# A change to a kernel

A Trainium2 kernel in Tile for eight cores. Each change is traced through the code before it is run; then its result is given, and at the end why.

## The inputs

From the reference program:

~~~python
kernel_name = 'mk_flamingo_gated_d1_seqx_r8_c1f298'
~~~

The reference program's inputs, by name, type and shape, before any split over the cores:

~~~text
x: bfloat16 [32, 64, 256]
ctx_2048: bfloat16 [32, 64, 256]
g_xattn: bfloat16 [1]
g_ffn: bfloat16 [1]
L0_xattn_Wq: bfloat16 [256, 256]
L0_xattn_bq: bfloat16 [256]
L0_xattn_Wkv: bfloat16 [256, 512]
L0_xattn_bkv: bfloat16 [512]
L0_xattn_Wp: bfloat16 [256, 256]
L0_xattn_bp: bfloat16 [256]
L0_ffn_router_weight: bfloat16 [8, 256]
L0_ffn_gate_up_proj: bfloat16 [8, 352, 256]
L0_ffn_down_proj: bfloat16 [8, 256, 176]
L0_ffn_sh_gate_w: bfloat16 [704, 256]
L0_ffn_sh_up_w: bfloat16 [704, 256]
L0_ffn_sh_down_w: bfloat16 [256, 704]
L0_ffn_shared_gate_w: bfloat16 [1, 256]
~~~

## The kernel

This version passes the check below.

~~~python
import numpy as np
import concourse.bass as bass
from concourse import mybir
from concourse.kernels.custom_comms.mesh import tile_mesh_allgather_device, tile_mesh_alltoall_device
AF = mybir.ActivationFunctionType
ALU = mybir.AluOpType
AX = mybir.AxisListType
ENG = mybir.EngineType
F32 = mybir.dt.float32
F16 = mybir.dt.float16
BF = mybir.dt.bfloat16
GROUPS = [list(range(8))]
CORE = ("core_a", "core_b", "hbm")
MAGIC = 12582912.0
NT = 16
LEAD = 7
def input_shard_spec():
    return {
        "L0_xattn_Wq": (None, CORE),
        "L0_xattn_bq": (CORE,),
    }
def kernel(tc, ins, outs):
    nc = tc.nc
    x = ins["x"][:, :, :].rearrange("b s d -> (b s) d")
    ctx = ins["ctx_2048"][:, :, :].rearrange("b s d -> (b s) d")
    out = outs[0][:, :, :].rearrange("b s d -> (b s) d")
    Wq, bq = ins["L0_xattn_Wq"], ins["L0_xattn_bq"]
    Wkv, bkv = ins["L0_xattn_Wkv"], ins["L0_xattn_bkv"]
    Wp, bp = ins["L0_xattn_Wp"], ins["L0_xattn_bp"]
    rw, gup, dwn = ins["L0_ffn_router_weight"], ins["L0_ffn_gate_up_proj"], ins["L0_ffn_down_proj"]
    sg, su, sd = ins["L0_ffn_sh_gate_w"], ins["L0_ffn_sh_up_w"], ins["L0_ffn_sh_down_w"]
    sgw = ins["L0_ffn_shared_gate_w"]
    pid = nc.partition_id()
    cst_np = np.zeros((128, 291), np.float32)
    cst_np[:, 0:128] = np.eye(128)
    for h in range(2):
        for d in range(16):
            cst_np[h * 16 + d, 128 + h * 32 + d] = 1.0
            cst_np[h * 32 + d, 257 + h * 16 + d] = 1.0
        cst_np[64 + h * 32, 289 + h] = 1.0
    cst_np[64:, 256] = 255.0
    cst_d = nc.inline_tensor(cst_np, name="cst_c")
    ind_np = np.zeros((128, 2176), np.float16)
    for f in range(2112):
        ind_np[min(f // 176, 8), f] = 1.0
    ind_d = nc.inline_tensor(ind_np, name="ind_c")
    dd = nc.dram_tensor("down_cols", [256, 2176], BF)
    with (
        tc.sbuf_pool(name="const", bufs=1) as cp,
        tc.sbuf_pool(name="work", bufs=2) as wp,
        tc.sbuf_pool(name="epool", bufs=11) as ep,
        tc.psum_pool(name="ps1", bufs=2) as ps1,
        tc.psum_pool(name="ps2", bufs=3) as ps2,
        tc.psum_pool(name="ps3", bufs=1) as ps3,
    ):
        ctxT = cp.tile([128, 2, 2048], BF, name="ctxT")
        xT = cp.tile([128, 2, 2048], BF, name="xT")
        sqT = cp.tile([128, 2, 2048], BF, name="sqT")
        wkv = cp.tile([128, 2, 64], BF, name="wkv")
        bkv_s = cp.tile([128, 64], BF, name="bkv_s")
        wq = cp.tile([128, 2, 32], BF, name="wq")
        cst = cp.tile([128, 291], F32, name="cst")
        bqb = cp.tile([128, 32], BF, name="bqb")
        gts = cp.tile([128, 2], BF, name="gts")
        bpb = cp.tile([128, 256], BF, name="bpb")
        wps = cp.tile([128, 2, 256], BF, name="wps")
        rws = cp.tile([9, 256], BF, name="rws")
        xown = cp.tile([128, 2, 256], BF, name="xown")
        wgT = cp.tile([128, 2, 2112], BF, name="wgT")
        wuT = cp.tile([128, 2, 2112], BF, name="wuT")
        dT = cp.tile([128, 17, 256], BF, name="dT")
        ind = cp.tile([128, 17, 128], F16, name="ind")
        ident = cst[:, 0:128]
        nc.vector.memset(bkv_s[:], 0.0)
        def tr(eng, dst, src, r0, r1):
            eng.dma_start_transpose(out=dst[:, :, r0:r1], in_=src[r0:r1, :])
        tbl = cp.tile([1, 1], F32, name="tbl")
        tbl2 = cp.tile([1, 1], F32, name="tbl2")
        nc.vector.memset(tbl[:], 0.0)
        xh = cp.tile([128, 2, 256], BF, name="xh")
        tr(nc.sync, ctxT, ctx, 0, 512)
        with nc.allow_non_contiguous_dma(reason="column slices of the kv weights"):
            for p in range(2):
                nc.scalar.dma_start(
                    out=wkv[:, :, p * 32 : p * 32 + 32],
                    in_=Wkv[:, bass.ds(pid * 32 + p * 256, 32)].rearrange("(k p) n -> p k n", p=128),
                )
            nc.scalar.dma_start(
                out=bkv_s[0:1, :],
                in_=bkv[:].rearrange("(p n) -> p n", p=2)[:, bass.ds(pid * 32, 32)].unsqueeze(0),
            )
        nc.scalar.activation(tbl[:], tbl[:], AF.Sqrt)
        nc.gpsimd.dma_start(out=wq[:], in_=Wq[:, :].rearrange("(k p) n -> p k n", p=128))
        nc.gpsimd.dma_start(out=xh[:], in_=x[0:256, :].rearrange("(t p) d -> p t d", p=128))
        nc.gpsimd.dma_start(out=cst[:], in_=cst_d[:, :])
        nc.gpsimd.dma_start(out=bqb[:], in_=bq[:].partition_broadcast(128))
        tr(nc.sync, xT, x, 0, 256)
        tr(nc.sync, ctxT, ctx, 512, 1024)
        tr(nc.sync, ctxT, ctx, 1024, 1536)
        tr(nc.sync, ctxT, ctx, 1536, 2048)
        tr(nc.sync, xT, x, 256, 1024)
        tr(nc.sync, xT, x, 1024, 2048)
        nc.sync.dma_start(out=gts[:, 0:1], in_=ins["g_xattn"][:].partition_broadcast(128))
        nc.sync.dma_start(out=gts[:, 1:2], in_=ins["g_ffn"][:].partition_broadcast(128))
        nc.sync.dma_start(out=rws[0:8, :], in_=rw[:, :])
        nc.sync.dma_start(out=rws[8:9, :], in_=sgw[:, :])
        nc.sync.dma_start(out=bpb[:], in_=bp[:].partition_broadcast(128))
        nc.sync.dma_start(out=wps[:], in_=Wp[:, :].rearrange("(k p) n -> p k n", p=128))
        for g in range(2):
            nc.sync.dma_start(out=xown[:, g, :], in_=x[bass.ds(pid * 128 + g * 1024, 128), :])
        nc.sync.dma_start(
            out=dd[:, 0:1408].rearrange("h (e i) -> h e i", e=8), in_=dwn[:, :, :].rearrange("e h i -> h e i")
        )
        nc.sync.dma_start(out=dd[:, 1408:2112], in_=sd[:, :])
        nc.sync.dma_start(out=dd[:, 2112:2176], in_=sd[:, 0:64])
        for e in range(8):
            nc.sync.dma_start_transpose(out=wgT[:, :, e * 176 : (e + 1) * 176], in_=gup[e, 0:176, :])
            nc.sync.dma_start_transpose(out=wuT[:, :, e * 176 : (e + 1) * 176], in_=gup[e, 176:352, :])
        nc.sync.dma_start_transpose(out=wgT[:, :, 1408:2112], in_=sg[:, :])
        nc.sync.dma_start_transpose(out=wuT[:, :, 1408:2112], in_=su[:, :])
        nc.sync.dma_start_transpose(out=dT[:], in_=dd[:, :])
        nc.sync.dma_start(out=ind[:], in_=ind_d[:, :].rearrange("e (c r) -> e c r", r=128))
        zer = cp.tile([128, 512], BF, name="zer")
        nc.vector.memset(zer[:], 0.0)
        sel0 = cp.tile([128, 128], BF, name="sel0")
        nc.vector.memset(sel0[:], 0.0)
        nc.vector.memset(sel0[0:1, :], 1.0)
        ones32 = cp.tile([32, 128], F32, name="ones32")
        nc.vector.memset(ones32[:], 1.0)
        o256 = cp.tile([128, 128], BF, name="o256")
        nc.vector.memset(o256[:], 1.0 / 256.0)
        n1024 = cp.tile([128, 128], F16, name="n1024")
        nc.vector.memset(n1024[:], -1024.0)
        ident16 = cp.tile([128, 128], F16, name="ident16")
        one16 = cp.tile([128, 1], BF, name="one16")
        nc.vector.memset(one16[:], 1.0 / 256.0)
        mhalf = cp.tile([128, NT], F32, name="mhalf")
        nc.vector.memset(mhalf[:], -0.5)
        Kn = cp.tile([128, NT, 2, 64], BF, name="Kn")
        Qn = cp.tile([128, NT, 2, 64], BF, name="Qn")
        nc.gpsimd.memset(Kn[:, :, :, 50:64], 0.0)
        nc.gpsimd.memset(Kn[:, :, :, 48:50], 1.0)
        nc.gpsimd.memset(Qn[:, :, :, 48:64], 0.0)
        Vst = cp.tile([128, NT, 128], F16, name="Vst")
        nc.gpsimd.memset(Vst[:, :, 64:128], 1.0)
        for h in range(2):
            nc.gpsimd.memset(Vst[:, :, h * 32 + 16 : h * 32 + 32], 0.0)
        identb = cp.tile([128, 128], BF, name="identb")
        bq4 = cp.tile([128, 32], F32, name="bq4")
        wc = cp.tile([128, 2, 32], F32, name="wc")
        wch = cp.tile([128, 2, 2, 33], BF, name="wch")
        cms = cp.tile([128, 32], F32, name="cms")
        nc.vector.memset(wch[:, 0, :, 32:33], 1.0 / 256.0)
        nc.vector.memset(wch[:, 1, :, 32:33], 0.0)
        KT = cp.tile([128, 2048], BF, name="KT")
        ks = cp.tile([128, NT, 64], F32, name="ks")
        rs = cp.tile([128, NT], F32, name="rs")
        qs = cp.tile([128, NT, 34], F32, name="qs")
        QT = cp.tile([128, 36, 128], BF, name="QT")
        svc = cp.tile([128, 1], F32, name="svc")
        gat = cp.tile([128, 34], F32, name="gat")
        vsum = cp.tile([128, 64], F16, name="vsum")
        tg = cp.tile([128, 2], F32, name="tg")
        rwT = cp.tile([128, 2, 9], F32, name="rwT")
        osend = [cp.tile([128, 8, 18], F32, name=f"osend{g}") for g in range(2)]
        orecv = [cp.tile([128, 8, 18], F32, name=f"orecv{g}") for g in range(2)]
        def quant(src, dst, n, order, name, te):
            sh = [128, n, 2, 16]
            lo_at, hi2_at = (16, 32) if order == "k" else (32, 16)
            am, sc, ri = (cp.tile([128, n, 2], F32, name=f"{v}{name}") for v in ("am", "sc", "ri"))
            qi, qh = (cp.tile(sh, F32, name=f"{v}{name}") for v in ("qi", "qh"))
            nc.vector.tensor_reduce(am[:], src, AX.X, ALU.max, apply_absolute_value=True)
            yield
            nc.vector.tensor_scalar(sc[:], am[:], 1.0 / 127.0, 1e-8, ALU.mult, ALU.max)
            yield
            nc.vector.reciprocal(ri[:], sc[:])
            yield
            te.tensor_tensor(qi[:], src, ri[:].unsqueeze(3).to_broadcast(sh), ALU.mult)
            yield
            nc.vector.tensor_scalar(qi[:], qi[:], MAGIC, MAGIC + 127.0, ALU.add, ALU.min)
            yield
            nc.vector.tensor_scalar(qi[:], qi[:], MAGIC - 127.0, MAGIC, ALU.max, ALU.subtract)
            yield
            hi = dst[:, :, :, 0:16]
            scb = sc[:].unsqueeze(3).to_broadcast(sh)
            if te is nc.vector:
                nc.vector.tensor_tensor(hi, qi[:], scb, ALU.mult)
            te.tensor_tensor(qh[:], qi[:], scb, ALU.mult)
            yield
            if te is not nc.vector:
                nc.scalar.copy(hi, qh[:])
                yield
            te.tensor_tensor(dst[:, :, :, lo_at : lo_at + 16], qh[:], hi, ALU.subtract)
            nc.scalar.copy(dst[:, :, :, hi2_at : hi2_at + 16], hi)
            yield
        def run(*gens, steps=None):
            gens = list(gens)
            n = 0
            while gens and (steps is None or n < steps):
                for g in list(gens):
                    try:
                        next(g)
                    except StopIteration:
                        gens.remove(g)
                n += 1
        V = {}
        def k_proj(q):
            pool, tag = (ps1, "s1") if q < 2 else (ps2, "s2")
            kv = pool.tile([128, 4, 64], F32, tag=tag, name="kvp")
            for j in range(4):
                t = q * 4 + j
                for k in range(2):
                    nc.tensor.matmul(
                        kv[:, j, :], ctxT[:, k, t * 128 : (t + 1) * 128], wkv[:, k, :], start=(k == 0), stop=False
                    )
                nc.tensor.matmul(kv[:, j, :], sel0[:], bkv_s[:], start=False, stop=True)
            nc.scalar.copy(ks[:, q * 4 : q * 4 + 4, :], kv[:])
        def k_quant(q):
            src = ks[:, q * 4 : q * 4 + 4, 0:32].rearrange("p t (h d) -> p t h d", h=2)
            return quant(src, Kn[:, q * 4 : q * 4 + 4, :, :], 4, "k", f"k{q}", nc.vector)
        def k_trans(q):
            tp = ps2.tile([128, 512], BF, tag="s2", name="ktp")
            for j in range(4):
                nc.tensor.transpose(
                    tp[:, j * 128 : (j + 1) * 128], Kn[:, q * 4 + j, :, :].rearrange("p h c -> p (h c)"), identb[:]
                )
            nc.scalar.copy(KT[:, q * 512 : (q + 1) * 512], tp[:])
        def squares(t0, n):
            c = slice(t0 * 128, (t0 + n) * 128)
            if t0 == 2:
                nc.gpsimd.tensor_tensor(sqT[:, :, c], xT[:, :, c], xT[:, :, c], ALU.mult)
            else:
                nc.scalar.activation(sqT[:, :, c], xT[:, :, c], AF.Square)
        def q_proj(t0, n, j0=0, j1=None):
            j1 = n if j1 is None else j1
            if j0 == 0:
                V["qp"] = ps2.tile([128, n, 34], F32, tag="s2", name="qp")
            qp = V["qp"]
            for j in range(j0, j1):
                c = slice((t0 + j) * 128, (t0 + j + 1) * 128)
                for k in range(2):
                    for s in range(2):
                        nc.tensor.matmul(
                            qp[:, j, 0:33],
                            xT[:, k, c],
                            wch[:, s, k, :],
                            start=(k == 0 and s == 0),
                            stop=(k == 1 and s == 1),
                        )
            for j in range(j0, j1):
                c = slice((t0 + j) * 128, (t0 + j + 1) * 128)
                for k in range(2):
                    nc.tensor.matmul(qp[:, j, 33:34], sqT[:, k, c], one16[:], start=(k == 0), stop=(k == 1))
            if j1 == n:
                nc.scalar.copy(qs[:, t0 : t0 + n, :], qp[:])
        def q_norm(t0, n):
            te = nc.gpsimd
            sl = slice(t0, t0 + n)
            m2 = cp.tile([128, n], F32, name=f"m2{t0}")
            v = cp.tile([128, n], F32, name=f"v{t0}")
            mean = qs[:, sl, 32]
            te.tensor_tensor(m2[:], mean, mean, ALU.mult)
            te.tensor_tensor(v[:], qs[:, sl, 33], m2[:], ALU.subtract)
            te.tensor_scalar(v[:], v[:], 0.0, 1e-5, ALU.max, ALU.add)
            nc.scalar.activation(m2[:], v[:], AF.Sqrt)
            yield
            nc.vector.reciprocal(rs[:, sl], m2[:])
            q = cp.tile([128, n, 32], F32, name=f"qn{t0}")
            te.tensor_tensor(q[:], qs[:, sl, 0:32], rs[:, sl].unsqueeze(2).to_broadcast([128, n, 32]), ALU.mult)
            te.tensor_tensor(q[:], q[:], bq4[:].unsqueeze(1).to_broadcast([128, n, 32]), ALU.add)
            yield
            src = q[:].rearrange("p t (h d) -> p t h d", h=2)
            yield from quant(src, Qn[:, sl, :, :], n, "q", f"q{t0}", te)
        def q_stats():
            st = cp.tile([128, 2, 6], F32, name="qst")
            mv = cp.tile([128, 2, 2], F32, name="qmv")
            nc.vector.bn_stats(st[:, 0, :], xh[:, 0, :])
            yield
            nc.vector.bn_stats(st[:, 1, :], xh[:, 1, :])
            yield
            for j in range(2):
                nc.vector.bn_aggr(mv[:, j, :], st[:, j, :])
            yield
            ve = cp.tile([128, 2], F32, name="qve")
            nc.vector.tensor_scalar(ve[:], mv[:, :, 1], 1e-5, None, ALU.add)
            nc.gpsimd.tensor_tensor(rs[:, 0:2], ve[:], mhalf[:, 0:2], ALU.pow)
            yield
        def q_weights(cm):
            nc.vector.tensor_copy(cms[:], cm[:])
            yield
            nc.vector.tensor_tensor(wc[:], wq[:], cms[:].unsqueeze(1).to_broadcast([128, 2, 32]), ALU.subtract)
            yield
            nc.vector.tensor_scalar(wc[:], wc[:], 0.25, None, ALU.mult)
            yield
            nc.vector.tensor_copy(wch[:, 0, :, 0:32], wc[:])
            yield
            nc.vector.tensor_tensor(wch[:, 1, :, 0:32], wc[:], wch[:, 0, :, 0:32], ALU.subtract)
            yield
        def q_first():
            qp = ps2.tile([128, 2, 32], F32, tag="s2", name="qp0")
            for j in range(2):
                c = slice(j * 128, (j + 1) * 128)
                for k in range(2):
                    for w in range(2):
                        nc.tensor.matmul(
                            qp[:, j, :],
                            xT[:, k, c],
                            wch[:, w, k, 0:32],
                            start=(k == 0 and w == 0),
                            stop=(k == 1 and w == 1),
                        )
            q = cp.tile([128, 2, 32], F32, name="qn0")
            V["q0"] = (qp, q)
        def q_first_quant():
            qp, q = V["q0"]
            for j in range(2):
                nc.vector.scalar_tensor_tensor(q[:, j, :], qp[:, j, :], rs[:, j : j + 1], bq4[:], ALU.mult, ALU.add)
            yield
            src = q[:].rearrange("p t (h d) -> p t h d", h=2)
            yield from quant(src, Qn[:, 0:2, :, :], 2, "q", "q0", nc.vector)
        def q_trans(t0, n):
            tp = ps2.tile([128, n * 128], BF, tag="s2", name="qtp")
            for j in range(n):
                nc.tensor.transpose(
                    tp[:, j * 128 : (j + 1) * 128], Qn[:, t0 + j, :, :].rearrange("p h c -> p (h c)"), identb[:]
                )
            nc.scalar.copy(
                QT[:].rearrange("p (s two) q -> p s two q", two=2)[:, t0 : t0 + n, 1, :],
                tp[:].rearrange("p (s q) -> p s q", q=128),
            )
        def v_scale(part):
            if part == 0:
                V["vam"] = vam = cp.tile([128, 32], F32, name="vam")
                nc.vector.tensor_reduce(
                    vam[:], ks[:, :, 32:64].rearrange("p t c -> p c t"), AX.X, ALU.max, apply_absolute_value=True
                )
                return
            vam = V["vam"]
            vp = ps3.tile([128, 512], F32, tag="acc", name="vp")
            nc.tensor.transpose(vp[0:32, 0:128], vam[:], ident)
            V["vp"] = vp
        def v_scales():
            V["sv"] = sv = cp.tile([32, 1], F32, name="sv")
            rv = cp.tile([32, 1], F32, name="rv")
            V["dg"] = dg = cp.tile([32, 32], F32, name="dg")
            nc.vector.tensor_reduce(sv[:], V["vp"][0:32, 0:128], AX.X, ALU.max)
            yield
            nc.vector.tensor_scalar(sv[:], sv[:], 1.0 / 127.0, 1e-8, ALU.mult, ALU.max)
            yield
            nc.vector.reciprocal(rv[:], sv[:])
            yield
            nc.vector.tensor_scalar(dg[:], cst[0:32, 0:32], rv[:], None, ALU.mult)
            yield
        def v_bcast():
            vp2 = ps3.tile([128, 512], F32, tag="acc", name="vp2")
            nc.tensor.matmul(vp2[:, 0:32], ones32[:], V["dg"][:], start=True, stop=True)
            nc.tensor.matmul(vp2[:, 32:33], cst[0:32, 128:256], V["sv"][:], start=True, stop=True)
            V["rvb"] = rvb = cp.tile([128, 33], F32, name="rvb")
            nc.scalar.copy(rvb[:], vp2[:, 0:33])
        def v_scaled():
            rvb = V["rvb"]
            vq = cp.tile([128, NT, 32], F32, name="vq")
            nc.gpsimd.tensor_tensor(
                vq[:], ks[:, :, 32:64], rvb[:, 0:32].unsqueeze(1).to_broadcast([128, NT, 32]), ALU.mult
            )
            nc.gpsimd.tensor_tensor(svc[:, 0:1], rvb[:, 32:33], cst[:, 256:257], ALU.add)
            nc.gpsimd.tensor_tensor(gat[:], cst[:, 257:291], svc[:].to_broadcast([128, 34]), ALU.mult)
            V["vq"] = vq
        def v_round():
            vq = V["vq"]
            nc.vector.tensor_scalar(vq[:], vq[:], MAGIC, MAGIC + 127.0, ALU.add, ALU.min)
            yield
            for h in range(2):
                nc.vector.tensor_scalar(
                    Vst[:, :, h * 32 : h * 32 + 16],
                    vq[:, :, h * 16 : h * 16 + 16],
                    MAGIC - 127.0,
                    MAGIC,
                    ALU.max,
                    ALU.subtract,
                )
            yield
        def v_sum():
            vsp = ps3.tile([128, 512], F32, tag="acc", name="vsp")
            for t in range(NT):
                nc.tensor.matmul(vsp[:, 0:64], ident16[:], Vst[:, t, 0:64], start=(t == 0), stop=(t == NT - 1))
            nc.scalar.copy(vsum[:], vsp[:, 0:64])
        mp, nm, Et, Rt, acc, accs = {}, {}, {}, {}, {}, {}
        S1 = {}
        def scores(i):
            t, kc = i // 4, i % 4
            S1[i] = s = ps1.tile([128, 2, 512], F32, tag="s1", name="s1")
            for _ in range(1 if 8 <= i < 15 else 0):
                for h in range(2):
                    r = slice(64 * h, 64 * h + 64)
                    nc.tensor.matmul(s[:, h, :], zer[r, 0:128], zer[r, :], start=True, stop=True)
            for h in range(2):
                nc.tensor.matmul(
                    s[:, h, :],
                    QT[64 * h : 64 * h + 64, 2 * t + 1, :],
                    KT[64 * h : 64 * h + 64, kc * 512 : (kc + 1) * 512],
                    start=True,
                    stop=True,
                )
        def row_max(i):
            t, kc = i // 4, i % 4
            if kc == 0:
                mp[t] = wp.tile([128, 4, 2], F32, name="mp")
            nc.vector.tensor_reduce(mp[t][:, kc, :], S1[i][:], AX.X, ALU.max)
            if kc == 3:
                nm[t] = wp.tile([128, 2], F32, name="nm")
                nc.vector.tensor_reduce(nm[t][:], mp[t][:].rearrange("p k h -> p h k"), AX.X, ALU.max, negate=True)
        def neg_max(t):
            eng = nc.vector if t == NT - 1 else nc.gpsimd
            eng.tensor_copy(Qn[:, t, :, 48:49], nm[t][:].unsqueeze(2))
            eng.tensor_tensor(Qn[:, t, :, 49:50], nm[t][:].unsqueeze(2), Qn[:, t, :, 48:49], ALU.subtract)
        def q2_trans(t):
            n = 2 if 2 <= t < NT - 2 else 1
            if t < 2:
                tp = ps3.tile([128, 2, 128], BF, tag="acc", name="q2p")
            else:
                if t == 2:
                    V["bank"] = ps3.tile([128, 512], F32, tag="acc", name="bank")
                tp = V["bank"][:, 256:384].bitcast(BF).rearrange("p (n q) -> p n q", n=2)
            for i in range(n):
                nc.tensor.transpose(tp[:, i, :], Qn[:, t + 2 * i, :, :].rearrange("p h c -> p (h c)"), identb[:])
            nc.scalar.copy(QT[:, 2 * t + 4 : 2 * t + 4 + n, :], tp[:, 0:n, :])
        def heat(n):
            w = [ps2.tile([128, 512], F32, tag="s2", name="heat") for _ in range(2)]
            for _ in range(n):
                for h in range(2):
                    r = slice(64 * h, 64 * h + 64)
                    nc.tensor.matmul(w[h][:], zer[r, 0:128], zer[r, :], start=True, stop=True)
        def scores_t(j, hold=False):
            tj, kj = j // 4, j % 4
            Et[j] = ep.tile([128, 2, 4, 128], F16, name="E")
            if j >= 58 and j % 2 == 0:
                s1 = ps1.tile([128, 2, 4, 128], F32, tag="s1", name="s1t")
                s2 = [s1[:, h, :, :] for h in range(2)]
            else:
                s2 = [ps2.tile([128, 4, 128], F32, tag="s2", name="s2") for _ in range(2)]
            for a in range(4):
                kt = kj * 4 + a
                for h in range(2):
                    nc.tensor.matmul(
                        s2[h][:, a, :],
                        KT[64 * h : 64 * h + 64, kt * 128 : (kt + 1) * 128],
                        QT[64 * h : 64 * h + 64, 2 * tj + 4, :],
                        start=True,
                        stop=True,
                    )
            for h in range(2):
                nc.scalar.activation(Et[j][:, h, :, :], s2[h] if j >= 58 and j % 2 == 0 else s2[h][:], AF.Exp)
            if not hold:
                round_t(j)
        def round_t(j):
            Rt[j] = ep.tile([128, 2, 4, 128], F16, name="R")
            eng = nc.vector if j >= 57 else nc.gpsimd
            eng.tensor_scalar(
                Rt[j][:].rearrange("p h a q -> p (h a q)"),
                Et[j][:].rearrange("p h a q -> p (h a q)"),
                255.0,
                1024.0,
                ALU.mult,
                ALU.add,
            )
        def units(js):
            return [(j, a) for j in js for a in range(4)]
        def values(js, us=None):
            for j, a in us or units(js):
                tj, kt = j // 4, (j % 4) * 4 + a
                if kt == 0:
                    acc[tj] = V["bank"][:, 128 * (tj % 2) : 128 * (tj % 2) + 128]
                    for m in range(2):
                        nc.tensor.matmul(
                            acc[tj][32 * m : 32 * m + 32, :],
                            vsum[:, 32 * m : 32 * m + 32],
                            n1024[:],
                            start=True,
                            stop=False,
                            skip_group_check=True,
                        )
                for m in range(4):
                    src = (Rt if m < 2 else Et)[j][:, m % 2, a, :]
                    nc.tensor.matmul(
                        acc[tj][32 * m : 32 * m + 32, :],
                        Vst[:, kt, 32 * m : 32 * m + 32],
                        src,
                        start=(kt == 0 and m >= 2),
                        stop=(kt == NT - 1),
                        skip_group_check=True,
                    )
        def drain(t):
            accs[t] = wp.tile([128, 128], F32, name="accs")
            (nc.scalar.copy if t < 12 or t == 14 else nc.vector.tensor_copy)(accs[t][:], acc[t])
        def out_trans(t):
            op = V["bank"][:, 384:418] if t < 12 else ps2.tile([128, 34], F32, tag="s2", name="op")[:]
            nc.tensor.matmul(op, accs[t][:], gat[:], start=True, stop=True)
            accs[t] = op
        def out_send(t):
            op = accs[t]
            o = osend[t // 8]
            copy = nc.scalar.copy if t < 12 or t == 14 else nc.vector.tensor_copy
            copy(o[:, t % 8, 0:16].bitcast(BF), op[:, 0:32])
            copy(o[:, t % 8, 16:18], op[:, 32:34])
        def exchange(g):
            tile_mesh_alltoall_device(tc, orecv[g][:], osend[g][:], replica_groups=GROUPS)
        F = [{}, {}]
        cbT = cp.tile([128, 128], F16, name="cbT")
        nc.gpsimd.memset(cbT[:], 0.0)
        def fps(g):
            return ps1 if g == 0 else ps2
        def ftag(g):
            return "s1" if g == 0 else "s2"
        def warm(g, n):
            if "z" not in F[g]:
                F[g]["z"] = ps3.tile([128, 256], F32, tag="acc", name="z")
                nc.tensor.matmul(F[g]["z"][:], zer[:, 0:128], zer[:, 0:256], start=True, stop=False)
                n -= 1
            for _ in range(n):
                nc.tensor.matmul(F[g]["z"][:], zer[:, 0:128], zer[:, 0:256], start=False, stop=False)
        def f_bias(g):
            F[g]["xb"] = xb = cp.tile([128, 256], F32, name=f"xb{g}")
            nc.vector.scalar_tensor_tensor(xb[:], bpb[:], tg[:, 0:1], xown[:, g, :], ALU.mult, ALU.add)
        def f_onorm(g):
            rz = wp.tile([128, 8, 2], F32, name="rz")
            F[g]["on"] = on = wp.tile([128, 8, 32], BF, name="on")
            nc.vector.reciprocal(rz[:], orecv[g][:, :, 16:18])
            nc.vector.tensor_tensor(
                on[:].rearrange("p r (h d) -> p r h d", h=2),
                orecv[g][:, :, 0:16].bitcast(BF).rearrange("p r (h d) -> p r h d", h=2),
                rz[:].unsqueeze(3).to_broadcast([128, 8, 2, 16]),
                ALU.mult,
            )
        def f_proj(g):
            on = F[g]["on"]
            tp = ps2.tile([128, 2, 128], BF, tag="s2", name="otp")
            for k in range(2):
                nc.tensor.transpose(tp[:, k, :], on[:].rearrange("p r c -> p (r c)")[:, k * 128 : (k + 1) * 128], identb[:])
            oT = wp.tile([128, 2, 128], BF, name="oT")
            (nc.scalar.copy if g == 0 else nc.vector.tensor_copy)(oT[:], tp[:])
            F[g]["oT"] = oT
        def f_wp(g):
            oT = F[g]["oT"]
            y = ps2.tile([128, 256], F32, tag="s2", name="y")
            for k in range(2):
                nc.tensor.matmul(y[:], oT[:, k, :], wps[:, k, :], start=(k == 0), stop=(k == 1))
            if g == 0:
                ys = cp.tile([128, 256], F32, name="ys")
                nc.scalar.copy(ys[:], y[:])
                y = ys
            F[g]["y"] = y
        def f_resid(g):
            F[g]["x1"] = x1 = cp.tile([128, 256], F32, name=f"x1{g}")
            nc.vector.scalar_tensor_tensor(x1[:], F[g]["y"][:], tg[:, 0:1], F[g]["xb"][:], ALU.mult, ALU.add)
            st2 = wp.tile([128, 6], F32, name="st2")
            F[g]["mv2"] = mv2 = wp.tile([128, 2], F32, name="mv2")
            nc.vector.bn_stats(st2[:], x1[:])
            nc.vector.bn_aggr(mv2[:], st2[:])
            F[g]["rstd"] = rstd = wp.tile([128, 1], F32, name="rstd")
            ve = wp.tile([128, 1], F32, name="ve")
            nc.vector.tensor_scalar(ve[:], mv2[:, 1:2], 1e-5, None, ALU.add)
            nc.gpsimd.tensor_tensor(rstd[:], ve[:], mhalf[:, 0:1], ALU.pow)
        def f_norm(g):
            F[g]["xcb"] = xcb = wp.tile([128, 256], BF, name="xcb")
            F[g]["xc"] = xc = wp.tile([128, 256], F32, name="xc")
            for o in (xcb, xc):
                (nc.gpsimd if g == 0 and o is xc else nc.vector).tensor_scalar(o[:], F[g]["x1"][:], F[g]["mv2"][:, 0:1], F[g]["rstd"][:], ALU.subtract, ALU.mult)
        def f_xt(g):
            if g == 0:
                xb = ps1.tile([128, 2, 128], BF, tag="s1", name="xbp")
            else:
                xb = ps2.tile([128, 2, 128], BF, tag="s2", name="xbp")
            for k in range(2):
                nc.tensor.transpose(xb[:, k, :], F[g]["xcb"][:, k * 128 : (k + 1) * 128], identb[:])
            F[g]["xnT"] = xnT = cp.tile([128, 2, 128], BF, name=f"xnT{g}")
            nc.scalar.copy(xnT[:], xb[:])
        def f_xft(g):
            xp = fps(g).tile([128, 2, 128], F32, tag=ftag(g), name="xp")
            for k in range(2):
                nc.tensor.transpose(xp[:, k, :], F[g]["xc"][:, k * 128 : (k + 1) * 128], ident)
            F[g]["xf"] = xf = wp.tile([128, 2, 128], F32, name="xf")
            (nc.scalar.copy if g == 0 else nc.vector.tensor_copy)(xf[:], xp[:])
        def f_route(g):
            xf = F[g]["xf"]
            lg = fps(g).tile([128, 9], F32, tag=ftag(g), name="lg")
            for k in range(2):
                nc.tensor.matmul(lg[:], xf[:, k, :], rwT[:, k, :], start=(k == 0), stop=(k == 1))
            F[g]["ls"] = ls = wp.tile([128, 9], F32, name="ls")
            nc.vector.tensor_copy(ls[:], lg[:])
            F[g]["m8"] = m8 = wp.tile([128, 8], F32, name="m8")
            nc.vector.max(m8[:], ls[:, 0:8])
            td2 = wp.tile([128, 2], F32, name="td2")
            nc.vector.tensor_tensor(td2[:, 0:1], m8[:, 0:1], m8[:, 1:2], ALU.subtract)
            nc.vector.tensor_copy(td2[:, 1:2], ls[:, 8:9])
            F[g]["td2"] = td2
        def f_tanh(g):
            td2 = F[g]["td2"]
            F[g]["th"] = th = wp.tile([128, 2], F32, name="th")
            nc.scalar.activation(th[:], td2[:], AF.Tanh, scale=0.5)
        def f_combine(g):
            ls, m8, th = F[g]["ls"], F[g]["m8"], F[g]["th"]
            eng = nc.gpsimd if g else nc.vector
            u2 = wp.tile([128, 1], F32, name="u2")
            eng.tensor_scalar(u2[:], th[:, 0:1], -0.5, 0.5, ALU.mult, ALU.add)
            F[g]["cb"] = cb = cp.tile([128, 9], F32, name=f"cb{g}")
            c2 = wp.tile([128, 8], F32, name="c2")
            eng.tensor_scalar(cb[:, 0:8], ls[:, 0:8], m8[:, 1:2], u2[:], ALU.is_ge, ALU.mult)
            eng.tensor_scalar(c2[:], ls[:, 0:8], m8[:, 0:1], th[:, 0:1], ALU.is_ge, ALU.mult)
            eng.tensor_tensor(cb[:, 0:8], cb[:, 0:8], c2[:], ALU.add)
            eng.tensor_scalar(cb[:, 8:9], th[:, 1:2], 0.5, 0.5, ALU.mult, ALU.add)
        def chunks(b):
            return range(4 * b, min(4 * b + 4, 17))
        def rows(c):
            return 128 if c < 16 else 64
        def f_cbt(g):
            tp = fps(g).tile([9, 128], F32, tag=ftag(g), name="cbp")
            nc.tensor.transpose(tp[:], F[g]["cb"][:], ident)
            nc.vector.tensor_copy(cbT[0:9, :], tp[:])
            F[g]["cbS"] = cp.tile([128, 17, 128], F16, name="cbS")
        def f_cbs(g, b, copy):
            p = ps2.tile([128, 4, 128], F32, tag="s2", name="cbb")
            cs = chunks(b)
            pr = rows(cs[0])
            for i, c in enumerate(cs):
                nc.tensor.matmul(p[0:pr, i, :], ind[:, c, 0:pr], cbT[:], start=True, stop=True)
            copy(F[g]["cbS"][0:pr, cs[0] : cs[-1] + 1, :], p[0:pr, 0 : len(cs), :])
        def f_gates(g, b, n=4):
            if g == 0 and b == 2:
                G = [ps2.tile([128, 4, 128], F32, tag="s2", name="G2") for _ in range(2)]
            else:
                G2 = ps1.tile([128, 2, 4, 128], F32, tag="s1", name="G")
                G = [G2[:, u, :, :] for u in range(2)]
            F[g]["G", b] = G
            f_gates2(g, b, chunks(b)[:n])
        def f_gates2(g, b, cs):
            G = F[g]["G", b]
            for c in cs:
                i = c - 4 * b
                pr = rows(c)
                for u, w in ((0, wgT), (1, wuT)):
                    for k in range(2):
                        nc.tensor.matmul(
                            G[u][0:pr, i, :],
                            w[:, k, c * 128 : c * 128 + pr],
                            F[g]["xnT"][:, k, :],
                            start=(k == 0),
                            stop=(k == 1),
                        )
        def f_act(g, b):
            G, cs = F[g]["G", b], chunks(b)
            n, pr = len(cs), rows(cs[0])
            sl = wp.tile([128, 4, 128], F32, name="sl")
            nc.scalar.activation(sl[0:pr, 0:n, :], G[0][0:pr, 0:n, :], AF.Silu)
            F[g]["h1", b] = h1 = cp.tile([128, 4, 128], BF, name=f"h1{b}")
            nc.vector.tensor_tensor(h1[0:pr, 0:n, :], sl[0:pr, 0:n, :], G[1][0:pr, 0:n, :], ALU.mult)
        def f_comb(g, b):
            cs = chunks(b)
            n, pr = len(cs), rows(cs[0])
            F[g]["hT", b] = hT = cp.tile([128, 4, 128], BF, name=f"hT{b}")
            nc.vector.tensor_tensor(
                hT[0:pr, 0:n, :], F[g]["h1", b][0:pr, 0:n, :], F[g]["cbS"][0:pr, cs[0] : cs[-1] + 1, :], ALU.mult
            )
        def f_down(g, b):
            first = "z" not in F[g]
            if first:
                F[g]["z"] = ps3.tile([128, 256], F32, tag="acc", name="z")
            for i, c in enumerate(chunks(b)):
                pr = rows(c)
                nc.tensor.matmul(
                    F[g]["z"][:], F[g]["hT", b][0:pr, i, :], dT[0:pr, c, :], start=first and c == 0, stop=(c == 16)
                )
        def f_out(g):
            F[g]["fo"] = fo = cp.tile([128, 256], BF, name=f"fo{g}")
            nc.vector.scalar_tensor_tensor(fo[:], F[g]["z"][:], tg[:, 1:2], F[g]["x1"][:], ALU.mult, ALU.add)
        def f_store(g):
            fa = cp.tile([128, 8, 256], BF, name=f"fa{g}")
            tile_mesh_allgather_device(tc, fa[:], F[g]["fo"][:], "R p f -> S p R f", replica_groups=GROUPS)
            nc.sync.dma_start(
                out=out[g * 1024 : (g + 1) * 1024, :].rearrange("(r p) d -> p r d", p=128), in_=fa[:]
            )
        with tc.manual_schedule(engines={ENG.PE, ENG.Activation, ENG.DVE, ENG.Pool}):
            wz = ps2.tile([128, 512], F32, tag="s2", name="wz")
            for _ in range(8):
                nc.tensor.matmul(wz[:], zer[:, 0:128], zer[:], start=True, stop=True)
            cm = ps3.tile([128, 32], F32, tag="acc", name="cm")
            for k in range(2):
                nc.tensor.matmul(cm[:], o256[:], wq[:, k, :], start=(k == 0), stop=(k == 1))
            run(q_weights(cm), q_stats())
            nc.gpsimd.tensor_copy(identb[:], ident)
            nc.gpsimd.tensor_copy(ident16[:], ident)
            nc.vector.tensor_scalar(bq4[:], bqb[:], 0.25, None, ALU.mult)
            kq = [k_quant(q) for q in range(4)]
            k_proj(0)
            q_first()
            k_proj(1)
            k_proj(2)
            qq0 = q_first_quant()
            run(kq[0], steps=2)
            run(kq[0], qq0)
            k_trans(0)
            q_trans(0, 2)
            k_proj(3)
            scores(0)
            squares(2, 6)
            run(kq[1], kq[2])
            k_trans(1)
            scores(1)
            k_trans(2)
            q_proj(2, 6)
            row_max(0)
            run(kq[3], steps=5)
            qq1 = q_norm(2, 6)
            run(qq1, steps=1)
            row_max(1)
            scores(2)
            run(kq[3])
            k_trans(3)
            heat(2)
            squares(8, 8)
            run(qq1, steps=1)
            row_max(2)
            scores(3)
            run(qq1, steps=4)
            row_max(3)
            pv_at, drain_at, op_at = {}, {}, {}
            for t in range(NT):
                p = {13: 66, 14: 69, 15: 71}.get(t, 4 * t + 15)
                u = units(range(4 * t, 4 * t + 4))
                cuts = (0, 6, 12, 16) if t < 13 else (0, 8, 16)
                for n in range(len(cuts) - 1):
                    pv_at[p + n] = u[cuts[n] : cuts[n + 1]]
                    if n:
                        del drain_at[p + n - 1]
                    drain_at[p + n] = t
                op_at[{12: 66, 13: 69, 14: 71, 15: 73}.get(t, p + 3)] = t
            q2_at = {4 * t + 5: t for t in range(1, NT - 1)}
            del q2_at[13]
            q2_at[14] = 2
            q2_at[65] = 15
            for i in range(4, 70):
                if i < 16:
                    scores(i)
                if i in (4, 5):
                    q_proj(8, 8, 4 * i - 16, 4 * i - 12)
                if i % 4 == 0 and i <= 64:
                    neg_max((i - 4) // 4)
                if i < 64:
                    row_max(i)
                if i == 4:
                    run(qq1, steps=4)
                    v_scale(0)
                if i == 5:
                    heat(2)
                    v_scale(1)
                    vs = v_scales()
                    run(qq1)
                    heat(2)
                if 5 <= i < 8:
                    run(vs, steps=1)
                if i == 6:
                    q2_trans(0)
                    q_trans(2, 2)
                    qq2 = q_norm(8, 8)
                    run(qq2, steps=1)
                    nc.scalar.activation(tg[:], gts[:], AF.Tanh)
                    heat(1)
                if i == 9:
                    v_bcast()
                    v_scaled()
                    vr = v_round()
                if LEAD < i <= LEAD + 8 or i - LEAD - 1 >= 57:
                    round_t(i - LEAD - 1)
                if 10 <= i < 12:
                    run(vr, steps=1)
                if i == 13:
                    v_sum()
                if 6 <= i < 20:
                    run(qq2, steps={7: 1, 8: 1, 9: 1, 10: 2, 13: 1, 14: 1, 18: 1}.get(i, 0))
                if i == 7:
                    run(vs, steps=1)
                if i in (21, 25):
                    run(qq2, steps=1)
                if i == 40:
                    rp = ps2.tile([128, 2, 16], BF, tag="s2", name="rp")
                    for k in range(2):
                        nc.tensor.transpose(rp[:, k, 0:9], rws[:, k * 128 : (k + 1) * 128], identb[0:9, 0:9])
                    nc.scalar.copy(rwT[:], rp[:, :, 0:9])
                if 0 <= i - LEAD < 64:
                    scores_t(i - LEAD, hold=i - LEAD < 8 or i - LEAD >= 57)
                if 16 <= i + 1 < 64:
                    scores(i + 1)
                if i in pv_at:
                    values(None, pv_at[i])
                if i == 65:
                    drain(12)
                    f_xft(0)
                if i in q2_at:
                    q2_trans(q2_at[i])
                if i in drain_at and i != 65:
                    drain(drain_at[i])
                if i in op_at:
                    out_trans(op_at[i])
                    out_send(op_at[i])
                    if op_at[i] % 8 == 7:
                        exchange(op_at[i] // 8)
                if i == 53:
                    f_onorm(0)
                if i == 55:
                    f_proj(0)
                    f_bias(0)
                if i == 56:
                    f_wp(0)
                if i == 57:
                    f_resid(0)
                if i == 60:
                    f_norm(0)
                if i == 64:
                    f_xt(0)
                if i == 66:
                    f_route(0)
                if i == 67:
                    f_tanh(0)
                if i == 68:
                    f_combine(0)
            scores_t(63, hold=True)
            round_t(62)
            values([58, 59])
            f_cbt(0)
            values([60, 61])
            values([62])
            drain(14)
            round_t(63)
            out_trans(14)
            out_send(14)
            values([63])
            nc.scalar.activation(tbl2[:], tbl[:], AF.Silu)
            drain(15)
            f_cbs(0, 0, nc.scalar.copy)
            out_trans(15)
            out_send(15)
            exchange(1)
            f_bias(1)
            f_gates(0, 0)
            f_gates(0, 1)
            f_act(0, 0)
            f_cbs(0, 1, nc.scalar.copy)
            f_gates(0, 2)
            f_onorm(1)
            f_comb(0, 0)
            f_proj(1)
            f_act(0, 1)
            f_wp(1)
            f_gates(0, 3)
            f_resid(1)
            f_act(0, 2)
            f_cbs(0, 2, nc.scalar.copy)
            f_gates(0, 4)
            f_cbs(0, 3, nc.scalar.copy)
            f_down(0, 0)
            f_cbs(0, 4, nc.scalar.copy)
            f_norm(1)
            f_comb(0, 1)
            f_xt(1)
            f_xft(1)
            f_act(0, 3)
            f_act(0, 4)
            f_down(0, 1)
            f_comb(0, 2)
            f_gates(1, 0, 2)
            f_route(1)
            f_gates2(1, 0, [2, 3])
            f_act(1, 0)
            f_tanh(1)
            f_combine(1)
            f_comb(0, 3)
            f_comb(0, 4)
            f_gates(1, 1)
            f_act(1, 1)
            f_down(0, 2)
            f_down(0, 3)
            f_down(0, 4)
            f_cbt(1)
            f_gates(1, 2)
            f_cbs(1, 0, nc.scalar.copy)
            f_act(1, 2)
            f_cbs(1, 1, nc.scalar.copy)
            f_out(0)
            f_store(0)
            f_comb(1, 0)
            f_cbs(1, 2, nc.scalar.copy)
            f_gates(1, 3)
            f_comb(1, 1)
            f_act(1, 3)
            f_cbs(1, 3, nc.scalar.copy)
            f_gates(1, 4)
            f_comb(1, 2)
            f_down(1, 0)
            f_act(1, 4)
            f_cbs(1, 4, nc.vector.tensor_copy)
            f_down(1, 1)
            f_comb(1, 3)
            f_down(1, 2)
            f_comb(1, 4)
            f_down(1, 3)
            f_down(1, 4)
            f_out(1)
            f_store(1)
~~~

## The check

Each version is built for the chip and then run in the instruction-level simulator with its race detector on. The run must end, and the outputs must be finite and agree with the reference within bounds. A version can fail by a data race, a semaphore race, a deadlock, NaN or inf, wrong values, a read of memory that it has not written, or a refusal by the build. The simulator fills memory that was never written with NaN and refuses most reads of bytes that still belong to an earlier tile. Tile gives a tile its slot at its first write; tiles of one tag take their slots in the order in which the code first writes them, while other ready work may be reordered; a deadlock over slots is found when the kernel is built.

## Change 1, to the kernel above

~~~diff
--- before.py
+++ after.py
@@ -434,11 +434,7 @@
         def scores_t(j, hold=False):
             tj, kj = j // 4, j % 4
             Et[j] = ep.tile([128, 2, 4, 128], F16, name="E")
-            if j >= 58 and j % 2 == 0:
-                s1 = ps1.tile([128, 2, 4, 128], F32, tag="s1", name="s1t")
-                s2 = [s1[:, h, :, :] for h in range(2)]
-            else:
-                s2 = [ps2.tile([128, 4, 128], F32, tag="s2", name="s2") for _ in range(2)]
+            s2 = [ps2.tile([128, 4, 128], F32, tag="s2", name="s2") for _ in range(2)]
             for a in range(4):
                 kt = kj * 4 + a
                 for h in range(2):
@@ -450,7 +446,7 @@
                         stop=True,
                     )
             for h in range(2):
-                nc.scalar.activation(Et[j][:, h, :, :], s2[h] if j >= 58 and j % 2 == 0 else s2[h][:], AF.Exp)
+                nc.scalar.activation(Et[j][:, h, :, :], s2[h][:], AF.Exp)
             if not hold:
                 round_t(j)
         def round_t(j):
@@ -583,11 +579,11 @@
             (nc.scalar.copy if g == 0 else nc.vector.tensor_copy)(xf[:], xp[:])
         def f_route(g):
             xf = F[g]["xf"]
-            lg = fps(g).tile([128, 9], F32, tag=ftag(g), name="lg")
+            lg = ps2.tile([128, 9], F32, tag="s2", name="lg")[:]
             for k in range(2):
-                nc.tensor.matmul(lg[:], xf[:, k, :], rwT[:, k, :], start=(k == 0), stop=(k == 1))
+                nc.tensor.matmul(lg, xf[:, k, :], rwT[:, k, :], start=(k == 0), stop=(k == 1))
             F[g]["ls"] = ls = wp.tile([128, 9], F32, name="ls")
-            nc.vector.tensor_copy(ls[:], lg[:])
+            nc.vector.tensor_copy(ls[:], lg)
             F[g]["m8"] = m8 = wp.tile([128, 8], F32, name="m8")
             nc.vector.max(m8[:], ls[:, 0:8])
             td2 = wp.tile([128, 2], F32, name="td2")
@@ -614,7 +610,7 @@
         def rows(c):
             return 128 if c < 16 else 64
         def f_cbt(g):
-            tp = fps(g).tile([9, 128], F32, tag=ftag(g), name="cbp")
+            tp = ps2.tile([9, 128], F32, tag="s2", name="cbp")
             nc.tensor.transpose(tp[:], F[g]["cb"][:], ident)
             nc.vector.tensor_copy(cbT[0:9, :], tp[:])
             F[g]["cbS"] = cp.tile([128, 17, 128], F16, name="cbS")
@@ -823,6 +819,14 @@
                     f_tanh(0)
                 if i == 68:
                     f_combine(0)
+                if i == 66:
+                    f_gates(0, 0, 2)
+                if i == 67:
+                    f_gates2(0, 0, [2, 3])
+                if i == 68:
+                    f_gates(0, 1, 2)
+                if i == 69:
+                    f_gates2(0, 1, [6, 7])
             scores_t(63, hold=True)
             round_t(62)
             values([58, 59])
@@ -841,43 +845,41 @@
             out_send(15)
             exchange(1)
             f_bias(1)
-            f_gates(0, 0)
-            f_gates(0, 1)
+            f_gates(0, 2)
             f_act(0, 0)
             f_cbs(0, 1, nc.scalar.copy)
-            f_gates(0, 2)
+            f_act(0, 1)
+            f_gates(0, 3)
+            f_comb(0, 0)
             f_onorm(1)
-            f_comb(0, 0)
+            f_act(0, 2)
+            f_down(0, 0)
             f_proj(1)
-            f_act(0, 1)
+            f_gates(0, 4)
             f_wp(1)
-            f_gates(0, 3)
+            f_comb(0, 1)
             f_resid(1)
-            f_act(0, 2)
+            f_act(0, 3)
             f_cbs(0, 2, nc.scalar.copy)
-            f_gates(0, 4)
+            f_down(0, 1)
             f_cbs(0, 3, nc.scalar.copy)
-            f_down(0, 0)
-            f_cbs(0, 4, nc.scalar.copy)
             f_norm(1)
-            f_comb(0, 1)
             f_xt(1)
             f_xft(1)
-            f_act(0, 3)
             f_act(0, 4)
-            f_down(0, 1)
+            f_gates(1, 0, 2)
             f_comb(0, 2)
-            f_gates(1, 0, 2)
             f_route(1)
-            f_gates2(1, 0, [2, 3])
-            f_act(1, 0)
+            f_cbs(0, 4, nc.scalar.copy)
             f_tanh(1)
             f_combine(1)
+            f_gates2(1, 0, [2, 3])
             f_comb(0, 3)
             f_comb(0, 4)
+            f_down(0, 2)
+            f_act(1, 0)
             f_gates(1, 1)
             f_act(1, 1)
-            f_down(0, 2)
             f_down(0, 3)
             f_down(0, 4)
             f_cbt(1)
~~~

### Trace

1. Hunks in order.
 - `scores_t`: the `s1t` branch for even j >= 58 goes. Every j takes two `s2` tiles, and Exp reads `s2[h][:]`.
 - `f_route`: `lg` moves to ps2/`s2` for both g and is held as an AP.
 - `f_cbt`: `cbp` moves to ps2/`s2` for both g.
 - Loop tail: `f_gates(0, 0, 2)` at i=66, `f_gates2(0, 0, [2, 3])` at 67, `f_gates(0, 1, 2)` at 68, `f_gates2(0, 1, [6, 7])` at 69. These touch tag `s1`, `wgT`, `wuT` and `xnT0`.
 - Tail after the loop: `f_gates(0,0)` and `f_gates(0,1)` go, and the gates, act, comb, cbs and down calls are reordered.

2. PSUM capacity. An `s1` slot is 2*512*4 = 4096 B, two banks, times 2 slots = 4 banks. `s2` has 3 banks and `acc` has 1, so all 8 are used as before. `lg` (36 B per partition) and `cbp` (512 B) fit an `s2` bank, so no slot grows.

3. How a deadlock would arise: PE, Activation, DVE and Pool follow code order. A tile whose first write needs a slot held by a tile with a reader later in the code could close a cycle. The question for each tag is therefore how many tiles with a pending reader exist at each first write.

4. Tag `s1` near the loop's end.
 - `scores(63)` is issued at i=62, and `row_max(63)` runs at i=63.
 - At i=64 `f_xt(0)` writes `xbp`, read by its own `nc.scalar.copy(xnT[:], xb[:])`.
 - At i=65 `f_xft(0)` writes `xp`, read by its own scalar copy.
 - At i=66 G(0,0) takes the slot of `xbp`. At i=68 G(0,1) takes the slot of `xp`.
 - Both G tiles now stay live until `f_act(0, 0)` and `f_act(0, 1)`, after the loop.

5. Does anything else want `s1` in that stretch? The old users were `s1t` for j=58, 60 and 62, `lg` for g=0 and `cbp` for g=0. All three were moved to `s2` by the diff. `scores(i + 1)` stops at i=62. Two live tiles sit on two slots and no third request comes.

6. Tag `s1` after the loop.
 - `f_gates(0, 2)` takes its branch `g == 0 and b == 2`, so it uses `s2`.
 - `f_act(0,0)` and `f_act(0,1)` both precede `f_gates(0, 3)`. G3 and then G4 take the freed slots.
 - `f_act(0, 3)` and `f_act(0, 4)` precede `f_gates(1, 0, 2)`.
 - `f_act(1, 0)` precedes `f_gates(1, 1)`, and `f_act(1,1)` precedes `f_gates(1, 2)`.
 - `f_act(1,2)` precedes `f_gates(1,3)`, and `f_act(1,3)` precedes `f_gates(1,4)`.
 There are never more than two live.

7. Tag `s2` in the loop. At i=66 `scores_t(59)` has two tiles, read by its Exps. Then `op` for t=12 is read by `out_send(12)`, and `lg` by `nc.vector.tensor_copy(ls[:], lg)`. At i=67 `scores_t(60)` again has two, read at once. At i=69 `scores_t(62)` has two, then `op` for t=13. After the loop `scores_t(63)` has two, then `cbp`, read by the copy into `cbT`, then op14, op15 and the `cbb` of block 0. Each is consumed before the next call, so the peak is two.

8. Tag `s2` across the held pair. `f_gates(0, 2)` writes two `G2` tiles, live until `f_act(0, 2)`. Between them come `f_act(0,0)`, `f_cbs(0, 1)`, `f_act(0,1)`, `f_gates(0,3)`, `f_comb(0,0)`, `f_onorm(1)`. Only `f_cbs(0,1)` asks for `s2`, making three, which is exactly the number of slots. `f_down(0,0)` uses `acc`. `f_proj(1)`, the next request, stands after `f_act(0, 2)`. This one is tight yet complete.

9. The other held `s2` tile is `y` for g=1, from `f_wp(1)` to `f_resid(1)`. Only `f_comb(0, 1)` lies between. Later users (cbs 2 and 3, `xbp`, `xp`, `lg`, cbs 4, `cbp`) are each read in their own function.

10. Are all chunks of the split gates written before they are read?
 - `chunks(0)[:2]` = 0, 1, then 2, 3. `chunks(1)[:2]` = 4, 5, then 6, 7, with i = c - 4 giving 0..3.
 - The loop is `range(4, 70)`, so i=69 runs.
 - `f_act(0, b)` reads 0:4 of both halves, all written.
 - `xnT0` is made at i=64, and `wgT`/`wuT` come from sync DMAs, traced earlier, whose waits Tile places. Nothing shows those loads waiting on PE.

11. Accumulation bits: `start` clears a whole bank in the written quadrants. In G each group is k=0, k=1 for one (i, u), closed before the next group in that bank, and u=0 and u=1 sit in different banks. Interleaved score or value matmuls write other banks. In `s2` of `scores_t` each matmul is single with start and stop. The old sums in G are data, not bits, and survive.

12. Producer order for group 0.
 - cbs(0,0) precedes comb(0,0), cbs(0,1) precedes comb(0,1), and cbs(0,2) precedes comb(0,2).
 - cbs(0,3) and cbs(0,4) precede comb(0,3) and comb(0,4).
 - Every act(0,b) precedes its comb.
 - Downs run 0, 1, 2, 3, 4, each after its comb, so `start` comes only at c=0 and `stop` at c=16.

13. Is `acc` free at `f_down(0, 0)`? The last user of `bank` is `drain(15)`, earlier in the code. `z` of group 1 first appears at `f_down(1,0)`, after `f_out(0)`.

14. Single-slot SBUF tiles shared by both groups.
 - `h10` is rewritten by `f_act(1,0)`, after comb(0,0). `h11` is rewritten by `f_act(1,1)`, after comb(0,1). `h12` is rewritten after comb(0,2).
 - `hT0` is rewritten by comb(1,0), after down(0,0).
 - `cbS` for g=1 is first written in `f_cbs(1,0)`, after comb(0,4).
 - `cbT` is rewritten in `f_cbt(1)`, after the last reader `f_cbs(0, 4)`. Rows 9 and up stay zero.

15. Group 1: norm, xt, xft, gates(1,0,2), route, tanh, combine, gates2, act(1,0). `xnT1` exists before the gates and `xf` before the route. `wp` tiles with two slots have one holder per group. The order of Pool and collective calls is unchanged, and `f_onorm(1)` waits only on `exchange(1)`, whose inputs come earlier on every engine.

16. Legality and banks: gates operands are unchanged, Exp reads fp32 PSUM into fp16 SBUF as the odd j already did, and `lg` as `tile(...)[:]` is an ordinary AP. The Trainium skill's PSUM page says two engines on one bank and quadrant at once collide. G, `s2` and `bank` are separate banks, and reuse of a slot waits for its readers.

17. Weighing: no fault was found. The riskiest new access is G(0,0) and G(0,1) holding both `s1` slots from i=68 past the loop. It is closed by the `cbp` move and the plain `s2` line in `scores_t`. Next is the full `s2` tag around `f_cbs(0,1)`, closed by `f_act(0, 2)` standing before `f_proj(1)`. The forecast is that this version should pass.

Verdict before the run: it passes the check (chance of passing: 93 in 100).

### Result

The version passed the check.

## Why change 1 passed

A near version produced NaN or inf:

~~~text
concourse.bass_interp.WorkerFailure: Worker process crashed during simulation: 6 (exit code 1)
Worker 6 raised bass_rust.NonfiniteError: rz_3316 has 11056 nonfinite elements, 33.740234375%
~~~

From that version to this one:

~~~diff
--- before.py
+++ after.py
@@ -580,5 +580,5 @@
         def f_route(g):
             xf = F[g]["xf"]
-            lg = ps2.tile([128, 9], F32, tag="s2", name="lg")[:] if g else V["bank"][:, 418:427]
+            lg = ps2.tile([128, 9], F32, tag="s2", name="lg")[:]
             for k in range(2):
                 nc.tensor.matmul(lg, xf[:, k, :], rwT[:, k, :], start=(k == 0), stop=(k == 1))
~~~

The riskiest place is where group 0's router logits `lg` land while a value accumulation is open. At i=66 `values` opens `acc[13]` in `V["bank"]` and runs 8 of its 16 key tiles; the rest follow at 67. `f_route(0)` stands later in the same trip, and its first matmul has `start=True`. By the PSUM skill page, such a matmul clears the written bits of the whole 2 KiB bank in every quadrant it writes, and the data stays. `lg` covers all 128 partitions.

The near version put `lg` in `V["bank"][:, 418:427]`, so its start cleared the bits of `acc[13]`. The next value matmuls then overwrote the partial sums, losing key tiles 0 to 7 and the `vsum` term. A denominator from the later keys alone can be zero, where all their Exp values round to zero in the F16 tile `Et`, and its reciprocal in `rz` infinite. That last link is likely, since the message names only `rz_3316`.

Here `lg = ps2.tile([128, 9], F32, tag="s2", name="lg")[:]` gives the logits their own bank. The old kernel was protected by `fps(g).tile`, which took a ps1 slot. Taking `s2` also leaves both `s1` slots to the early gates.

On a chip. No chip run of this version is shown, and a pass in the simulator leaves that open.

The trace in hindsight. The forecast was right. Steps 5 and 6 settle the `s1` slots and steps 7 to 9 the `s2` slots. Step 11 states the bit rule but tests it on G and `scores_t`, not on `lg` beside the open `acc[13]`; step 16 separates `s2` from `bank` without naming that hazard. Two steps are false. Step 7, "then op14, op15 and the `cbb` of block 0": the code runs `f_cbs(0, 0, nc.scalar.copy)` before `out_trans(15)`, so `cbb` comes before op15. Step 15, "`wp` tiles with two slots have one holder per group": `sl` is made in every `f_act`, five times per group, each read inside that call. The pass settles the doubt about slot deadlock.

To carry over. When a small matmul result is moved to another PSUM tile, list the accumulation groups open in that bank at that point of the issue order, because its `start=True` clears the written bits of the whole bank in the quadrants it writes.
